# A change to a kernel

A Trainium2 kernel in raw Bass. Each change is traced through the code before it is run; then its result is given, and at the end why.

## The inputs

From the reference program:

~~~python
kernel_name = 'mk_seq_postln_d1_jaxref_r4_5dc73c'
_drawn_inputs = setup_inputs
def setup_inputs(seed: int=0):
    np.random.seed(seed)
    _w = jnp.asarray
    def _L0_attn_setup():
        import jax, jax.numpy as jnp
        import numpy as np
        B, L, D = (8, 1024, 256)
        key = jax.random.key(seed)
        k1, k2, k3, k4, k5 = jax.random.split(key, 5)
        s = 1.0 / np.sqrt(D)
        return {'x': jax.random.normal(k1, (B, L, D), dtype=jnp.float32), 'Wg': jax.random.uniform(k2, (1, D), dtype=jnp.float32, minval=-s, maxval=s), 'bg': jax.random.uniform(k3, (1,), dtype=jnp.float32, minval=-s, maxval=s), 'Wout': jax.random.uniform(k4, (D, D), dtype=jnp.float32, minval=-s, maxval=s), 'bout': jax.random.uniform(k5, (D,), dtype=jnp.float32, minval=-s, maxval=s)}
    _L0_attn_in = _L0_attn_setup()
    def _L0_ffn_setup():
        import jax, jax.numpy as jnp
        import numpy as np
        DIM = 256
        def _reference_tuple_inner(x, W_r, W_k, W_v, mu_r, mu_k):
            B, T, C = x.shape
            x_prev = jnp.concatenate([jnp.zeros((B, 1, C), x.dtype), x[:, :-1, :]], axis=1)
            xr = mu_r * x + (1.0 - mu_r) * x_prev
            xk = mu_k * x + (1.0 - mu_k) * x_prev
            r = jax.nn.sigmoid(jnp.einsum('btc,dc->btd', xr, W_r))
            k = jnp.einsum('btc,dc->btd', xk, W_k)
            k_act = jnp.square(jax.nn.relu(k))
            out = r * jnp.einsum('btc,dc->btd', k_act, W_v)
            new_state = x[:, -1, :]
            return (out, new_state)
        key = jax.random.key(seed)
        ks = jax.random.split(key, 6)
        B, T, C = (8, 512, DIM)
        x = jax.random.normal(ks[0], (B, T, C), dtype=jnp.float32)
        s = 1.0 / np.sqrt(C)
        W_r = jax.random.uniform(ks[1], (C, C), jnp.float32, -s, s)
        W_k = jax.random.uniform(ks[2], (C, C), jnp.float32, -s, s)
        W_v = jax.random.uniform(ks[3], (C, C), jnp.float32, -s, s)
        mu_r = jax.random.uniform(ks[4], (C,), jnp.float32)
        mu_k = jax.random.uniform(ks[5], (C,), jnp.float32)
        return {'x': x, 'W_r': W_r, 'W_k': W_k, 'W_v': W_v, 'mu_r': mu_r, 'mu_k': mu_k}
    _L0_ffn_in = _L0_ffn_setup()
    _d = {'L0_attn_x': _L0_attn_in['x'], 'L0_attn_Wg': _L0_attn_in['Wg'], 'L0_attn_bg': _L0_attn_in['bg'], 'L0_attn_Wout': _L0_attn_in['Wout'], 'L0_attn_bout': _L0_attn_in['bout'], 'L0_ffn_W_r': _L0_ffn_in['W_r'], 'L0_ffn_W_k': _L0_ffn_in['W_k'], 'L0_ffn_W_v': _L0_ffn_in['W_v'], 'L0_ffn_mu_r': _L0_ffn_in['mu_r'], 'L0_ffn_mu_k': _L0_ffn_in['mu_k']}
    _x0 = _d['L0_attn_x']
    _d['L0_attn_x'] = jax.random.normal(jax.random.fold_in(jax.random.key(seed), 1), (2, 2048, 256), dtype=_x0.dtype)
    del _x0
    return _d
def setup_inputs(seed=0):
    import zlib
    import numpy as np
    out = dict(_drawn_inputs(seed))
    spreads = {}
    factors = {'L0_ffn_W_r': 3.084, 'L0_ffn_mu_r': 6.452}
    for name, (base, spread) in spreads.items():
        noise = np.random.default_rng([zlib.crc32(name.encode()), seed]).standard_normal(out[name].shape)
        drawn = base * np.exp(spread * noise) if base else spread * noise
        out[name] = jnp.asarray(drawn.astype(out[name].dtype))
    for name, factor in factors.items():
        out[name] = (out[name] * factor).astype(out[name].dtype)
    return out
~~~

## The kernel

This version passes the check below. Lines that stand in the diff are not repeated here, as marked.

~~~python
from contextlib import ExitStack
import concourse.bass as bass
from concourse import mybir
P = 128
GROUP = 512
TILES = GROUP // P
ALU = mybir.AluOpType
ACT = mybir.ActivationFunctionType
F32 = mybir.dt.float32
# ... lines 10 to 16 stand in the diff
    def after(self, n=1):
        return Step(self.j + (self.b + n) // 2, (self.b + n) % 2)
    def count(self, each=1, part=None):
        return (self.j * 2 + self.b) * each + (each if part is None else part)
def build(nc, x, Wg, bg, WoutT, bout, WrT, WkT, WvT, mus, out):
    B, T, C = x.shape
    HALVES = C // P
    STEPS = B * T // GROUP
    assert B == 2 and C == 2 * P and T % GROUP == 0 and STEPS >= 6
    x_steps = x.rearrange("b (j k p) c -> b j p k c", p=P, k=TILES)
    out_steps = out.rearrange("b (j k p) c -> b j p k c", p=P, k=TILES)
    def rows(w):
        return w.rearrange("(h p) n -> p h n", p=P)
    with ExitStack() as ctx:
        def sb(name, shape, dtype=F32):
            return ctx.enter_context(nc.sbuf_tensor(name, shape, dtype))
        def psum(name, shape):
            return ctx.enter_context(nc.psum_tensor(name, shape, F32))
        def sem(name):
            return ctx.enter_context(nc.semaphore(name))
        wout = sb("wout", [P, HALVES, C])
        wk = sb("wk", [P, HALVES, C])
        wr = sb("wr", [P, HALVES, C])
        wv = sb("wv", [P, HALVES, C])
# ... lines 41 to 46 stand in the diff
        bout_parts = sb("bout_parts", [P, C], F32R)
        bout_hi = sb("bout_hi", [P, C], F32R)
        ones = sb("ones", [P, P], F32R)
        bg_col = sb("bg_col", [P, 1])
        mu = sb("mu", [P, 2, HALVES])
        one_minus_mu = sb("one_minus_mu", [P, 2, HALVES])
        ident = sb("ident", [P, P])
        minus_half = sb("minus_half", [P, TILES])
        minus_one = sb("minus_one", [P, TILES])
        eps = sb("eps", [P, TILES])
        settled_pool = sb("settled_pool", [P, 1])
        settled_dve = sb("settled_dve", [P, 1])
        x_tok = [sb(f"x_tok{b}", [P, TILES, C]) for b in range(2)]
        gated_x = [sb(f"gated_x{b}", [P, TILES, C]) for b in range(2)]
        gate = [sb(f"gate{b}", [P, 3, TILES]) for b in range(2)]
        decay = [sb(f"decay{b}", [P, GROUP]) for b in range(2)]
# ... lines 63 to 76 stand in the diff
        k_act = sb("k_act", [P, HALVES, GROUP])
        k_hi = sb("k_hi", [P, HALVES, GROUP], F32R)
        k_lo = sb("k_lo", [P, HALVES, GROUP], F32R)
        r_gate = sb("r_gate", [P, TILES, C])
        rv = sb("rv", [P, TILES, C])
        pair_yT_r = [psum(f"pair_yT_r{h}", [P, GROUP]) for h in range(2)]
        pair_gx_attn = [psum(f"pair_gx_attn{h}", [P, GROUP]) for h in range(2)]
# ... lines 84 to 90 stand in the diff
        s_mu = sem("s_mu")
        s_wk = sem("s_wk")
        s_wr = sem("s_wr")
        s_wv = sem("s_wv")
        s_ident = sem("s_ident")
        s_const = sem("s_const")
        s_zeros = sem("s_zeros")
        s_omm = sem("s_omm")
        s_bias_zero = sem("s_bias_zero")
        s_bias_hi = sem("s_bias_hi")
# ... lines 101 to 106 stand in the diff
        s_gate = sem("s_gate")
        s_one_minus = sem("s_one_minus")
        s_gx = sem("s_gx")
        s_decay_t = sem("s_decay_t")
        s_gx_t = sem("s_gx_t")
        s_decay = sem("s_decay")
        s_scan = sem("s_scan")
        s_hidden_hi = sem("s_hidden_hi")
        s_hidden_lo = sem("s_hidden_lo")
        s_attn = sem("s_attn")
        s_z1 = sem("s_z1")
        s_st1 = sem("s_st1")
        s_mom1 = sem("s_mom1")
        s_ln1 = sem("s_ln1")
        s_y = sem("s_y")
        s_yT = sem("s_yT")
        s_carry = sem("s_carry")
# ... lines 124 to 129 stand in the diff
        s_k_hi = sem("s_k_hi")
        s_k_lo = sem("s_k_lo")
        s_r = sem("s_r")
        s_sig = sem("s_sig")
        s_v = sem("s_v")
        s_rv = sem("s_rv")
        s_z2 = sem("s_z2")
        s_st2 = sem("s_st2")
# ... lines 138 to 143 stand in the diff
        def all_steps(engine, body):
            body(Step(0, 0), STEPS - 1)
            with engine.Fori(0, STEPS // 2 - 2) as i:
                body(Step(i, 1), 3)
# ... lines 148 to 153 stand in the diff
            return t[:, 2 * h:2 * h + 2, :].rearrange("p k c -> p (k c)")
        block = ctx.enter_context(nc.Block())
        @block.sync
        def _(sp):
            def load(step):
                if not starts(step, 2):
                    sp.wait_ge(s_dot, step.after(-2).count())
                    sp.wait_ge(s_gx, step.after(-2).count())
                    sp.wait_ge(s_z1, step.after(-2).count(2))
                sp.dma_start(x_tok[step.b][:, :, :], x_steps[step.b, step.j]).then_inc(s_x[step.b], 16)
            def store(step):
                sp.wait_ge(s_out, step.count())
                sp.dma_start(out_steps[step.b, step.j], out_tok[step.b][:, :, :]).then_inc(s_stored[step.b], 16)
            def body(step, to_come):
                if to_come >= 3:
                    load(step.after(3))
                if not starts(step, 1):
# ... lines 171 to 186 stand in the diff
            gp.memset(ident[:, :], 0.0).then_inc(s_const, 1)
            pool.wait_ge(s_const, 1)
            gp.affine_select(out=ident[:, :], in_=ident[:, :], compare_op=ALU.not_equal, fill=1.0, base=0,
                             pattern=[[-1, P]], channel_multiplier=1).then_inc(s_ident, 1)
# ... lines 191 to 196 stand in the diff
                    gp.tensor_tensor(hidden_lo[step.b][:, h, :], hidden[step.b][:, h, :], hidden_hi[step.b][:, h, :].bitcast(F32),
                                     ALU.subtract).then_inc(s_hidden_lo, 1)
            def scale_and_offset(n, s_small, s_moments, step):
                pool.wait_ge(s_moments, step.count())
                gp.tensor_tensor(norm[:, n, 0, :], moments[:, n, :, 1], eps[:, :], ALU.add).then_inc(s_small, 1)
                gp.tensor_tensor(norm[:, n, 1, :], moments[:, n, :, 0], minus_one[:, :], ALU.mult).then_inc(s_small, 1)
                pool.wait_ge(s_small, step.count(4, 2))
                gp.tensor_tensor(norm[:, n, 2, :], norm[:, n, 0, :], minus_half[:, :], ALU.pow).then_inc(s_small, 1)
# ... lines 205 to 225 stand in the diff
                    split_hidden(step.after(2))
# ... lines 227 to 255 stand in the diff
                if not starts(step, 2):
                    act.wait_ge(s_decay_t, step.after(-2).count())
                    act.wait_ge(s_gx_t, step.after(-2).count(2))
                sc.activation(gate[b][:, 1, :], gate[b][:, 0, :], ACT.Sigmoid, bias=bg_col[:, 0:1]).then_inc(s_gate, 1)
                act.wait_ge(s_gate, step.count())
                sc.activation(gate[b][:, 2, :], gate[b][:, 1, :], ACT.Identity, scale=-1.0, bias=1.0).then_inc(s_one_minus, 1)
                for k in range(TILES):
                    last = sc.activation(gated_x[b][:, k, :], x_tok[b][:, k, :], ACT.Copy, scale=gate[b][:, 1, k:k + 1])
                last.then_inc(s_gx, 1)
            def copy_decay(step):
                b = step.b
                act.wait_ge(s_decay_t, step.count())
# ... lines 268 to 274 stand in the diff
                    act.wait_ge(s_mix_r, step.after(-2).count(2))
                sc.activation(w[:, :, :, 0:1], w[:, :, :, GROUP:GROUP + 1], ACT.Copy).then_inc(s_carry, 1)
                act.wait_ge(s_carry, step.count())
# ... lines 278 to 286 stand in the diff
                    sc.activation(hidden_hi[step.b][:, h, :], hidden[step.b][:, h, :], ACT.Copy).then_inc(s_hidden_hi, 1)
            def norm1(step):
                act.wait_ge(s_ln1, step.count(4))
                for k in range(TILES):
                    sc.activation(y_tok[step.b][:, k, :], z1[:, k, :], ACT.Identity, scale=norm[:, 0, 2, k:k + 1],
                                  bias=norm[:, 0, 3, k:k + 1]).then_inc(s_y, 1)
            def relu_squared(step, h):
                act.wait_ge(s_k, step.count(2, h + 1))
                sc.activation(relu_k[:, h, :], pair_k_v[h][:, :], ACT.Relu).then_inc(s_relu, 1)
                act.wait_ge(s_relu, step.count(2, h + 1))
                sc.activation(k_act[:, h, :], relu_k[:, h, :], ACT.Square).then_inc(s_kact, 1)
                act.wait_ge(s_kact, step.count(2, h + 1))
                sc.activation(k_hi[:, h, :], k_act[:, h, :], ACT.Copy).then_inc(s_k_hi, 1)
            def r_sigmoid(step):
                for h in range(2):
# ... lines 302 to 308 stand in the diff
                if to_come >= 2:
                    copy_decay(step.after(2))
# ... lines 311 to 334 stand in the diff
            def gate_dot(step):
                b = step.b
                if not starts(step, 1):
                    dve.wait_ge(s_x[b], (step.j + b) * 16)
# ... lines 339 to 346 stand in the diff
                last.then_inc(s_dot, 1)
            def scan(step):
                b = step.b
                dve.wait_ge(s_decay, step.count())
                if not starts(step, 2):
                    dve.wait_ge(s_scan, step.after(-2).count(2))
                    dve.wait_ge(s_hidden_hi, step.after(-2).count(2))
                    dve.wait_ge(s_hidden_lo, step.after(-2).count(2))
                for h in range(HALVES):
                    dve.wait_ge(s_gx_t, step.count(2, h + 1))
                    v.tensor_tensor_scan(hidden[b][:, h, :], decay[b][:, :], pair_gx_attn[h][:, :],
                                         hidden[b][:, h, GROUP - 1:GROUP], ALU.mult, ALU.add).then_inc(s_scan, 1)
            def tile_stats(n, z, s_ready, s_st, s_mom, step):
                for k in range(TILES):
                    if k % 2 == 0:
                        dve.wait_ge(s_ready, step.count(2, k // 2 + 1))
                    last = v.bn_stats(stats[:, n, k, :], z[:, k, :])
                last.then_inc(s_st, 1)
                dve.wait_ge(s_st, step.count())
                v.tensor_copy(settled_dve[:, :], stats[:, n, 0, 0:1])
                for k in range(TILES):
                    last = v.bn_aggr(moments[:, n, k, :], stats[:, n, k, :])
                last.then_inc(s_mom, 1)
            def residual1(step, banks=pair_gx_attn):
                for h in range(2):
                    dve.wait_ge(s_attn, step.count(2, h + 1))
                    v.tensor_tensor(pair(z1, h), banks[h][:, :], pair(x_tok[step.b], h), ALU.add).then_inc(s_z1, 1)
# ... lines 374 to 384 stand in the diff
                for h in range(2):
# ... lines 386 to 396 stand in the diff
                if to_come >= 2:
# ... lines 398 to 404 stand in the diff
            for b in range(2):
                v.memset(hidden[b][:, :, GROUP - 1:GROUP], 0.0).then_inc(s_zeros, 1)
                v.memset(shifted[b][:, :, :, GROUP:GROUP + 1], 0.0).then_inc(s_zeros, 1)
            dve.wait_ge(s_gate_w, 32)
            gate_dot(Step(0, 0))
            gate_dot(Step(0, 1))
            dve.wait_ge(s_mu, 16)
            v.tensor_scalar(one_minus_mu[:, :, :], mu[:, :, :], -1.0, 1.0, ALU.mult, ALU.add).then_inc(s_omm, 1)
            dve.wait_ge(s_bout, 16 * 2)
            dve.wait_ge(s_bias_zero, 2)
            v.tensor_copy(bout_parts[0:1, :], bout_row[0:1, :]).then_inc(s_bias, 1)
            v.tensor_copy(bout_hi[LO_ROW:LO_ROW + 1, :], bout_row[LO_ROW:LO_ROW + 1, :]).then_inc(s_bias_hi, 1)
            dve.wait_ge(s_bias_hi, 1)
# ... lines 418 to 429 stand in the diff
            def transpose_gated(step):
                b = step.b
                pe.wait_ge(s_one_minus, step.count())
                if not starts(step, 2):
                    pe.wait_ge(s_decay, step.after(-2).count())
                for k in range(TILES):
                    last = t.transpose(decay_ps[b][:, k * P:(k + 1) * P],
                                       gate[b][:, 2, k:k + 1].to_broadcast([P, P]), ident[:, :])
                last.then_inc(s_decay_t, 1)
                pe.wait_ge(s_gx, step.count())
                if not starts(step, 2):
                    pe.wait_ge(s_z1, step.after(-1).count(2))
                if not starts(step, 1) and starts(step, 2):
                    pe.wait_ge(s_scan, 2)
                for h in range(HALVES):
                    for k in range(TILES):
                        last = t.transpose(pair_gx_attn[h][:, k * P:(k + 1) * P],
                                           gated_x[b][:, k, h * P:(h + 1) * P], ident[:, :])
                    last.then_inc(s_gx_t, 1)
            def token_product(banks, lhs, w, s_done):
                for h in range(2):
                    for k in (2 * h, 2 * h + 1):
                        for c in range(HALVES):
                            last = t.matmul(banks[h][:, (k % 2) * C:(k % 2 + 1) * C], lhs[:, c, k * P:(k + 1) * P],
                                            w[:, c, :], start=(c == 0), stop=(c == HALVES - 1))
                    last.then_inc(s_done, 1)
            def split_token_product(banks, x_hi, x_lo, w_hi, w_lo, s_done, bias=False):
                for h in range(2):
                    for k in (2 * h, 2 * h + 1):
                        columns = banks[h][:, (k % 2) * C:(k % 2 + 1) * C]
                        if bias:
                            t.matmul(columns, ones[:, :], bout_parts[:, :], start=True, stop=False)
                        for n, (x_part, w_part, c) in enumerate(
                                [(x, w, c) for c in range(HALVES) for x, w in ((x_lo, w_hi), (x_hi, w_lo), (x_hi, w_hi))]):
                            last = t.matmul(columns, x_part[:, c, k * P:(k + 1) * P], w_part[:, c, :],
                                            start=(n == 0 and not bias), stop=(n == 3 * HALVES - 1))
                    last.then_inc(s_done, 1)
            def attn(step, banks=pair_gx_attn):
# ... lines 468 to 520 stand in the diff
    import numpy as np
    import concourse.bacc as bacc
    from concourse.bass_utils import run_bass_kernel_spmd
    nc = bacc.Bacc("TRN2", target_bir_lowering=False, num_devices=1)
    arrays = {
        "x": L0_attn_x, "Wg": L0_attn_Wg, "bg": L0_attn_bg, "WoutT": np.transpose(L0_attn_Wout), "bout": L0_attn_bout,
        "WrT": np.transpose(L0_ffn_W_r), "WkT": np.transpose(L0_ffn_W_k), "WvT": np.transpose(L0_ffn_W_v),
        "mus": np.transpose(np.stack([L0_ffn_mu_k, L0_ffn_mu_r]).reshape(2, -1, P), (2, 0, 1)),
    }
    arrays = {n: np.ascontiguousarray(a) for n, a in arrays.items()}
    ins = [nc.dram_tensor(n, a.shape, mybir.dt.from_np(a.dtype), kind="ExternalInput").ap() for n, a in arrays.items()]
    out = nc.dram_tensor("out", arrays["x"].shape, F32, kind="ExternalOutput").ap()
    build(nc, *ins, out)
    ran = run_bass_kernel_spmd(nc, [arrays], core_ids=[0])
    return ran.results[0]["out"]
~~~

## The check

Each version is built for the chip and then run in the instruction-level simulator with its race detector on. The run must end, and the outputs must be finite and agree with the reference within bounds. A version can fail by a data race, a semaphore race, a deadlock, NaN or inf, wrong values, a read of memory that it has not written, or a refusal by the build. The simulator fills memory that was never written with NaN and refuses most reads of bytes that still belong to an earlier tile.

## Change 1, to the kernel above

~~~diff
--- before.py
+++ after.py
@@ -10,7 +10,7 @@
 F32R = mybir.dt.float32r
 EPS = 1e-5
 LO_ROW = 32
-WARM_UP = 16
+WARM_UP = (12, 4, 14)
 class Step:
     def __init__(self, j, b):
         self.j, self.b = j, b
@@ -41,6 +41,8 @@
         wg_rows = sb("wg_rows", [P, C])
         wout_hi = sb("wout_hi", [P, HALVES, C], F32R)
         wout_lo = sb("wout_lo", [P, HALVES, C], F32R)
+        wk_hi = sb("wk_hi", [P, HALVES, C], F32R)
+        wk_lo = sb("wk_lo", [P, HALVES, C], F32R)
         wv_hi = sb("wv_hi", [P, HALVES, C], F32R)
         wv_lo = sb("wv_lo", [P, HALVES, C], F32R)
         bout_row = sb("bout_row", [P, C])
@@ -63,14 +65,17 @@
         hidden = [sb(f"hidden{b}", [P, HALVES, GROUP]) for b in range(2)]
         y_tok = [sb(f"y_tok{b}", [P, TILES, C]) for b in range(2)]
         shifted = [sb(f"shifted{b}", [P, 2, HALVES, GROUP + 1]) for b in range(2)]
+        z2 = [sb(f"z2_{b}", [P, TILES, C]) for b in range(2)]
+        out_last = sb("out_last", [P, TILES, C])
         out_tok = [sb(f"out_tok{b}", [P, TILES, C]) for b in range(2)]
         dot_terms = sb("dot_terms", [P, 2, TILES, C])
         z1 = sb("z1", [P, TILES, C])
-        z2 = sb("z2", [P, TILES, C])
         stats = sb("stats", [P, 2, TILES, 6])
         moments = sb("moments", [P, 2, TILES, 2])
         norm = sb("norm", [P, 2, 4, TILES])
         mixed = sb("mixed", [P, 2, HALVES, GROUP])
+        mixed_hi = sb("mixed_hi", [P, HALVES, GROUP], F32R)
+        mixed_lo = sb("mixed_lo", [P, HALVES, GROUP], F32R)
         hidden_hi = [sb(f"hidden_hi{b}", [P, HALVES, GROUP], F32R) for b in range(2)]
         hidden_lo = [sb(f"hidden_lo{b}", [P, HALVES, GROUP], F32R) for b in range(2)]
         relu_k = sb("relu_k", [P, HALVES, GROUP])
@@ -84,7 +89,7 @@
         pair_k_v = [psum(f"pair_k_v{h}", [P, GROUP]) for h in range(2)]
         decay_ps = [psum(f"decay_ps{b}", [P, GROUP]) for b in range(2)]
         s_x = [sem(f"s_x{b}") for b in range(2)]
-        s_x_first = [sem(f"s_x_first{k}") for k in range(TILES)]
+        s_x_first = [sem(f"s_x_first{h}") for h in range(2)]
         s_gate_w = sem("s_gate_w")
         s_bout = sem("s_bout")
         s_wout = sem("s_wout")
@@ -101,6 +106,8 @@
         s_bias = sem("s_bias")
         s_wout_hi = sem("s_wout_hi")
         s_wout_lo = sem("s_wout_lo")
+        s_wk_hi = sem("s_wk_hi")
+        s_wk_lo = sem("s_wk_lo")
         s_wv_hi = sem("s_wv_hi")
         s_wv_lo = sem("s_wv_lo")
         s_dot = sem("s_dot")
@@ -124,6 +131,8 @@
         s_shift = sem("s_shift")
         s_mix_k = sem("s_mix_k")
         s_mix_r = sem("s_mix_r")
+        s_mixed_hi = sem("s_mixed_hi")
+        s_mixed_lo = sem("s_mixed_lo")
         s_k = sem("s_k")
         s_relu = sem("s_relu")
         s_kact = sem("s_kact")
@@ -138,6 +147,9 @@
         s_mom2 = sem("s_mom2")
         s_ln2 = sem("s_ln2")
         s_out = sem("s_out")
+        s_last_act = sem("s_last_act")
+        s_last_dve = sem("s_last_dve")
+        s_last_stored = [sem(f"s_last_stored{h}") for h in range(2)]
         s_stored = [sem(f"s_stored{b}") for b in range(2)]
         def starts(step, before):
             return isinstance(step.j, int) and 2 * step.j + step.b < before
@@ -148,6 +160,9 @@
                 body(Step(i, 1).after(1), 3)
             for n in range(STEPS - 3, STEPS):
                 body(Step(n // 2, n % 2), STEPS - 1 - n)
+        LAST = Step(STEPS // 2 - 1, 1)
+        def y_banks(to_come):
+            return pair_yT_r if to_come else pair_gx_attn
         def flat(t):
             return t[:, :, :].rearrange("p k c -> p (k c)")
         def pair(t, h):
@@ -171,16 +186,21 @@
                     store(step.after(-1))
             for b in range(2):
                 sp.sem_inc(s_stored[b], 16)
-            for k in range(TILES):
-                sp.dma_start(x_tok[0][:, k, :], x_steps[0, 0][:, k, :]).then_inc(s_x_first[k], 16)
+            for h in range(2):
+                sp.dma_start(x_tok[0][:, 2 * h:2 * h + 2, :], x_steps[0, 0][:, 2 * h:2 * h + 2, :]).then_inc(s_x_first[h], 16)
+            sp.dma_start(wout[:, :, :], rows(WoutT)).then_inc(s_wout, 16)
             load(Step(0, 1))
             sp.dma_start(wk[:, :, :], rows(WkT)).then_inc(s_wk, 16)
             sp.dma_start(wv[:, :, :], rows(WvT)).then_inc(s_wv, 16)
+            sp.dma_start(wr[:, :, :], rows(WrT)).then_inc(s_wr, 16)
             load(Step(1, 0))
             all_steps(sp, body)
-            store(Step(STEPS // 2 - 1, 1))
-            for b in range(2):
-                sp.wait_ge(s_stored[b], 16 * (STEPS // 2 + 1))
+            sp.wait_ge(s_last_dve, 1)
+            sp.dma_start(out_steps[LAST.b, LAST.j][:, 2:4, :], out_last[:, 2:4, :]).then_inc(s_last_stored[1], 16)
+            sp.wait_ge(s_stored[0], 16 * (STEPS // 2 + 1))
+            sp.wait_ge(s_stored[1], 16 * (STEPS // 2))
+            for h in range(2):
+                sp.wait_ge(s_last_stored[h], 16)
         @block.gpsimd
         def _(pool):
             gp = nc.gpsimd
@@ -191,6 +211,11 @@
             for tile, value in ((minus_half, -0.5), (minus_one, -1.0), (eps, EPS)):
                 gp.memset(tile[:, :], value).then_inc(s_const, 1)
             pool.wait_ge(s_const, 4)
+            def split_mixed(step):
+                for h in range(HALVES):
+                    pool.wait_ge(s_mixed_hi, step.count(2, h + 1))
+                    gp.tensor_tensor(mixed_lo[:, h, :], mixed[:, 0, h, :], mixed_hi[:, h, :].bitcast(F32),
+                                     ALU.subtract).then_inc(s_mixed_lo, 1)
             def split_hidden(step):
                 for h in range(HALVES):
                     pool.wait_ge(s_hidden_hi, step.count(2, h + 1))
@@ -205,21 +230,22 @@
                 pool.wait_ge(s_small, step.count(4, 3))
                 gp.tensor_tensor(norm[:, n, 3, :], norm[:, n, 1, :], norm[:, n, 2, :], ALU.mult).then_inc(s_small, 1)
             def residual2(step):
-                if not starts(step, 1):
-                    pool.wait_ge(s_out, step.after(-1).count())
                 for h in range(2):
                     pool.wait_ge(s_rv, step.count(2, h + 1))
-                    gp.tensor_tensor(pair(z2, h), pair(rv, h), pair(y_tok[step.b], h), ALU.add).then_inc(s_z2, 1)
+                    gp.tensor_tensor(pair(z2[step.b], h), pair(rv, h), pair(y_tok[step.b], h), ALU.add).then_inc(s_z2, 1)
             def norm2(step):
                 if not starts(step, 2):
                     pool.wait_ge(s_stored[step.b], step.j * 16 + 16)
                 pool.wait_ge(s_ln2, step.count(4, 4))
                 gp.tensor_tensor(settled_pool[:, :], norm[:, 1, 3, 0:1], norm[:, 1, 2, 0:1], ALU.mult)
                 for k in range(TILES):
-                    last = gp.tensor_scalar(out_tok[step.b][:, k, :], z2[:, k, :], norm[:, 1, 2, k:k + 1],
+                    last = gp.tensor_scalar(out_tok[step.b][:, k, :], z2[step.b][:, k, :], norm[:, 1, 2, k:k + 1],
                                             norm[:, 1, 3, k:k + 1], ALU.mult, ALU.add)
                 last.then_inc(s_out, 1)
             def body(step, to_come):
+                split_mixed(step)
+                if not starts(step, 1):
+                    residual2(step.after(-1))
                 if to_come >= 1:
                     scale_and_offset(0, s_ln1, s_mom1, step.after(1))
                 if to_come >= 2:
@@ -227,29 +253,19 @@
                 if not starts(step, 1):
                     scale_and_offset(1, s_ln2, s_mom2, step.after(-1))
                     norm2(step.after(-1))
-                residual2(step)
-            pool.wait_ge(s_wout_hi, 1)
-            gp.tensor_tensor(flat(wout_lo), flat(wout), flat(wout_hi).bitcast(F32), ALU.subtract).then_inc(s_wout_lo, 1)
-            split_hidden(Step(0, 0))
             scale_and_offset(0, s_ln1, s_mom1, Step(0, 0))
             split_hidden(Step(0, 1))
-            pool.wait_ge(s_wv_hi, 1)
-            gp.tensor_tensor(flat(wv_lo), flat(wv), flat(wv_hi).bitcast(F32), ALU.subtract).then_inc(s_wv_lo, 1)
             all_steps(pool, body)
-            last_step = Step(STEPS // 2 - 1, 1)
-            scale_and_offset(1, s_ln2, s_mom2, last_step)
-            norm2(last_step)
+            scale_and_offset(1, s_ln2, s_mom2, LAST)
         @block.scalar
         def _(act):
             sc = nc.scalar
+            sc.preload_act_table(ACT.Sigmoid)
             act.dma_start(wg_rows[:, :], Wg.to_broadcast([P, C])).then_inc(s_gate_w, 16)
             act.dma_start(bg_col[:, :], bg.rearrange("(a n) -> a n", a=1).to_broadcast([P, 1])).then_inc(s_gate_w, 16)
-            act.dma_start(wout[:, :, :], rows(WoutT)).then_inc(s_wout, 16)
             for row in (0, LO_ROW):
                 act.dma_start(bout_row[row:row + 1, :], bout.rearrange("(a n) -> a n", a=1)).then_inc(s_bout, 16)
             act.dma_start(mu[:, :, :], mus).then_inc(s_mu, 16)
-            act.dma_start(wr[:, :, :], rows(WrT)).then_inc(s_wr, 16)
-            sc.preload_act_table(ACT.Sigmoid)
             def gate_and_gated_x(step):
                 b = step.b
                 act.wait_ge(s_dot, step.count())
@@ -268,7 +284,7 @@
                 if not starts(step, 2):
                     act.wait_ge(s_scan, step.after(-2).count(2))
                 sc.activation(decay[b][:, :], decay_ps[b][:, :], ACT.Copy).then_inc(s_decay, 1)
-            def shift(step):
+            def shift(step, banks):
                 b = step.b
                 w = shifted[b]
                 if not starts(step, 2):
@@ -278,9 +294,16 @@
                 for h in range(HALVES):
                     act.wait_ge(s_yT, step.count(2, h + 1))
                     for n in range(2):
-                        last = sc.activation(w[:, n, h, 1:GROUP + 1], pair_yT_r[h][:, :], ACT.Copy,
+                        last = sc.activation(w[:, n, h, 1:GROUP + 1], banks[h][:, :], ACT.Copy,
                                              scale=one_minus_mu[:, n, h:h + 1])
                     last.then_inc(s_shift, 1)
+            def mixed_high(step):
+                for h in range(HALVES):
+                    act.wait_ge(s_mix_k, step.count(2, h + 1))
+                    sc.activation(mixed_hi[:, h, :], mixed[:, 0, h, :], ACT.Copy).then_inc(s_mixed_hi, 1)
+            def weight_high(w, w_hi, s_loaded, s_high):
+                act.wait_ge(s_loaded, 16)
+                sc.activation(flat(w_hi), flat(w), ACT.Copy).then_inc(s_high, 1)
             def hidden_high(step):
                 for h in range(HALVES):
                     act.wait_ge(s_scan, step.count(2, h + 1))
@@ -302,7 +325,8 @@
                     act.wait_ge(s_r, step.count(2, h + 1))
                     sc.activation(pair(r_gate, h), pair_yT_r[h][:, :], ACT.Sigmoid).then_inc(s_sig, 1)
             def body(step, to_come):
-                shift(step)
+                shift(step, y_banks(to_come))
+                mixed_high(step)
                 if to_come >= 2:
                     gate_and_gated_x(step.after(2))
                 relu_squared(step, 0)
@@ -311,24 +335,30 @@
                 relu_squared(step, 1)
                 if to_come >= 2:
                     hidden_high(step.after(2))
-                r_sigmoid(step)
                 if to_come >= 1:
                     norm1(step.after(1))
+                r_sigmoid(step)
             act.wait_ge(s_gate_w, 32)
             gate_and_gated_x(Step(0, 0))
             copy_decay(Step(0, 0))
-            act.wait_ge(s_wout, 16)
-            sc.activation(flat(wout_hi), flat(wout), ACT.Copy).then_inc(s_wout_hi, 1)
+            weight_high(wout, wout_hi, s_wout, s_wout_hi)
+            hidden_high(Step(0, 0))
             gate_and_gated_x(Step(0, 1))
             copy_decay(Step(0, 1))
-            hidden_high(Step(0, 0))
+            weight_high(wk, wk_hi, s_wk, s_wk_hi)
             hidden_high(Step(0, 1))
-            act.wait_ge(s_wv, 16)
-            sc.activation(flat(wv_hi), flat(wv), ACT.Copy).then_inc(s_wv_hi, 1)
+            weight_high(wv, wv_hi, s_wv, s_wv_hi)
             norm1(Step(0, 0))
             act.wait_ge(s_omm, 1)
             act.wait_ge(s_zeros, 4)
             all_steps(act, body)
+            act.wait_ge(s_ln2, LAST.count(4))
+            for k in (0, 1):
+                last = sc.activation(out_last[:, k, :], z2[LAST.b][:, k, :], ACT.Identity,
+                                     scale=norm[:, 1, 2, k:k + 1], bias=norm[:, 1, 3, k:k + 1])
+            last.then_inc(s_last_act, 1)
+            act.wait_ge(s_last_act, 1)
+            act.dma_start(out_steps[LAST.b, LAST.j][:, 0:2, :], out_last[:, 0:2, :]).then_inc(s_last_stored[0], 16)
         @block.vector
         def _(dve):
             v = nc.vector
@@ -339,8 +369,8 @@
                 if not starts(step, 2):
                     dve.wait_ge(s_gate, step.after(-2).count())
                 for k in range(TILES):
-                    if starts(step, 1):
-                        dve.wait_ge(s_x_first[k], 16)
+                    if starts(step, 1) and k % 2 == 0:
+                        dve.wait_ge(s_x_first[k // 2], 16)
                     last = v.tensor_tensor_reduce(out=dot_terms[:, b, k, :], in0=x_tok[b][:, k, :], in1=wg_rows[:, :],
                                                   scale=1.0, scalar=0.0, op0=ALU.mult, op1=ALU.add,
                                                   accum_out=gate[b][:, 0, k:k + 1])
@@ -374,11 +404,11 @@
             def split_k(step, h):
                 dve.wait_ge(s_k_hi, step.count(2, h + 1))
                 v.tensor_tensor(k_lo[:, h, :], k_act[:, h, :], k_hi[:, h, :].bitcast(F32), ALU.subtract).then_inc(s_k_lo, 1)
-            def mix(step):
+            def mix(step, banks):
                 for n, s_mix in ((0, s_mix_k), (1, s_mix_r)):
                     for h in range(HALVES):
                         dve.wait_ge(s_shift, step.count(2, h + 1))
-                        v.scalar_tensor_tensor(out=mixed[:, n, h, :], in0=pair_yT_r[h][:, :], scalar=mu[:, n, h:h + 1],
+                        v.scalar_tensor_tensor(out=mixed[:, n, h, :], in0=banks[h][:, :], scalar=mu[:, n, h:h + 1],
                                                in1=shifted[step.b][:, n, h, 0:GROUP], op0=ALU.mult,
                                                op1=ALU.add).then_inc(s_mix, 1)
             def gate_v(step):
@@ -386,11 +416,14 @@
                     dve.wait_ge(s_v, step.count(2, h + 1))
                     dve.wait_ge(s_sig, step.count(2, h + 1))
                     v.tensor_tensor(pair(rv, h), pair_k_v[h][:, :], pair(r_gate, h), ALU.mult).then_inc(s_rv, 1)
+            def weight_low(w, w_hi, w_lo, s_high, s_low):
+                dve.wait_ge(s_high, 1)
+                v.tensor_tensor(flat(w_lo), flat(w), flat(w_hi).bitcast(F32), ALU.subtract).then_inc(s_low, 1)
             def body(step, to_come):
                 if to_come >= 2:
                     gate_dot(step.after(2))
-                mix(step)
                 if to_come >= 1:
+                    mix(step, y_banks(to_come))
                     residual1(step.after(1))
                     tile_stats(0, z1, s_z1, s_st1, s_mom1, step.after(1))
                 split_k(step, 0)
@@ -398,7 +431,10 @@
                     scan(step.after(2))
                 split_k(step, 1)
                 if not starts(step, 1):
-                    tile_stats(1, z2, s_z2, s_st2, s_mom2, step.after(-1))
+                    before = step.after(-1)
+                    tile_stats(1, z2[before.b], s_z2, s_st2, s_mom2, before)
+                if to_come == 1:
+                    mix(step.after(1), y_banks(0))
                 gate_v(step)
             v.memset(bout_parts[:, :].bitcast(F32), 0.0).then_inc(s_bias_zero, 1)
             v.memset(ones[:, :].bitcast(F32), 1.0).then_inc(s_bias_zero, 1)
@@ -418,12 +454,28 @@
             v.tensor_tensor(bout_parts[LO_ROW:LO_ROW + 1, :], bout_row[LO_ROW:LO_ROW + 1, :],
                             bout_hi[LO_ROW:LO_ROW + 1, :].bitcast(F32), ALU.subtract).then_inc(s_bias, 1)
             dve.wait_ge(s_zeros, 4)
+            weight_low(wout, wout_hi, wout_lo, s_wout_hi, s_wout_lo)
             scan(Step(0, 0))
+            for h in range(HALVES):
+                dve.wait_ge(s_hidden_hi, h + 1)
+                v.tensor_tensor(hidden_lo[0][:, h, :], hidden[0][:, h, :], hidden_hi[0][:, h, :].bitcast(F32),
+                                ALU.subtract).then_inc(s_hidden_lo, 1)
             scan(Step(0, 1))
+            weight_low(wk, wk_hi, wk_lo, s_wk_hi, s_wk_lo)
             residual1(Step(0, 0), pair_k_v)
             tile_stats(0, z1, s_z1, s_st1, s_mom1, Step(0, 0))
+            weight_low(wv, wv_hi, wv_lo, s_wv_hi, s_wv_lo)
             all_steps(dve, body)
-            tile_stats(1, z2, s_z2, s_st2, s_mom2, Step(STEPS // 2 - 1, 1))
+            for h in range(2):
+                dve.wait_ge(s_rv, LAST.count(2, h + 1))
+                v.tensor_tensor(pair(z2[LAST.b], h), pair(rv, h), pair(y_tok[LAST.b], h), ALU.add).then_inc(s_z2, 1)
+            dve.wait_ge(s_ln2, LAST.after(-1).count(4, 2))
+            tile_stats(1, z2[LAST.b], s_z2, s_st2, s_mom2, LAST)
+            dve.wait_ge(s_ln2, LAST.count(4))
+            for k in (2, 3):
+                last = v.tensor_scalar(out_last[:, k, :], z2[LAST.b][:, k, :], norm[:, 1, 2, k:k + 1],
+                                       norm[:, 1, 3, k:k + 1], ALU.mult, ALU.add)
+            last.then_inc(s_last_dve, 1)
         @block.tensor
         def _(pe):
             t = nc.tensor
@@ -468,53 +520,69 @@
                 pe.wait_ge(s_hidden_hi, step.count(2))
                 pe.wait_ge(s_hidden_lo, step.count(2))
                 split_token_product(banks, hidden_hi[step.b], hidden_lo[step.b], wout_hi, wout_lo, s_attn, bias=True)
-            def transpose_y(step):
+            def transpose_y(step, banks):
                 pe.wait_ge(s_y, step.count(4))
-                if not starts(step, 1):
+                if banks is pair_yT_r and not starts(step, 1):
                     pe.wait_ge(s_sig, step.after(-1).count(2))
                 for h in range(HALVES):
                     for k in range(TILES):
-                        last = t.transpose(pair_yT_r[h][:, k * P:(k + 1) * P],
+                        last = t.transpose(banks[h][:, k * P:(k + 1) * P],
                                            y_tok[step.b][:, k, h * P:(h + 1) * P], ident[:, :])
                     last.then_inc(s_yT, 1)
             def k_product(step):
-                pe.wait_ge(s_mix_k, step.count(2))
-                if not starts(step, 1):
+                if starts(step, 1):
+                    pe.wait_ge(s_wk_hi, 1)
+                    pe.wait_ge(s_wk_lo, 1)
+                else:
                     pe.wait_ge(s_rv, step.after(-1).count(2))
+                for c in range(HALVES):
+                    pe.wait_ge(s_mixed_hi, step.count(2, c + 1))
+                    for h in range(HALVES):
+                        for w_part in (wk_lo, wk_hi):
+                            t.matmul(pair_k_v[h][:, :], w_part[:, c, h * P:(h + 1) * P], mixed_hi[:, c, :],
+                                     start=(c == 0 and w_part is wk_lo), stop=False)
+                pe.wait_ge(s_mixed_lo, step.count(2))
                 for h in range(HALVES):
                     for c in range(HALVES):
-                        last = t.matmul(pair_k_v[h][:, :], wk[:, c, h * P:(h + 1) * P], mixed[:, 0, c, :],
-                                        start=(c == 0), stop=(c == HALVES - 1))
+                        last = t.matmul(pair_k_v[h][:, :], wk_hi[:, c, h * P:(h + 1) * P], mixed_lo[:, c, :],
+                                        start=False, stop=(c == HALVES - 1))
                     last.then_inc(s_k, 1)
             def r_product(step):
+                if starts(step, 1):
+                    pe.wait_ge(s_wr, 16)
                 pe.wait_ge(s_mix_r, step.count(2))
                 token_product(pair_yT_r, mixed[:, 1], wr, s_r)
             def v_product(step):
+                if starts(step, 1):
+                    pe.wait_ge(s_wv_hi, 1)
+                    pe.wait_ge(s_wv_lo, 1)
                 pe.wait_ge(s_k_hi, step.count(2))
                 pe.wait_ge(s_k_lo, step.count(2))
                 split_token_product(pair_k_v, k_hi, k_lo, wv_hi, wv_lo, s_v)
             def body(step, to_come):
-                transpose_y(step)
                 if to_come >= 1:
+                    transpose_y(step, pair_yT_r)
                     attn(step.after(1))
                 k_product(step)
                 if to_come >= 2:
                     transpose_gated(step.after(2))
                 r_product(step)
+                if to_come == 1:
+                    transpose_y(step.after(1), y_banks(0))
                 v_product(step)
+            def keep_warm(n):
+                for _ in range(n):
+                    t.matmul(pair_yT_r[0][:, 0:P], ident[:, :], ident[:, :], start=True, stop=True)
             pe.wait_ge(s_ident, 1)
-            for _ in range(WARM_UP):
-                t.matmul(pair_k_v[0][:, 0:P], ident[:, :], ident[:, :], start=True, stop=True)
+            keep_warm(WARM_UP[0])
             transpose_gated(Step(0, 0))
+            keep_warm(WARM_UP[1])
             pe.wait_ge(s_wout_hi, 1)
             pe.wait_ge(s_wout_lo, 1)
             pe.wait_ge(s_bias, 2)
+            attn(Step(0, 0), pair_k_v)
             transpose_gated(Step(0, 1))
-            attn(Step(0, 0), pair_k_v)
-            pe.wait_ge(s_wk, 16)
-            pe.wait_ge(s_wr, 16)
-            pe.wait_ge(s_wv_hi, 1)
-            pe.wait_ge(s_wv_lo, 1)
+            keep_warm(WARM_UP[2])
             all_steps(pe, body)
 def kernel(L0_attn_x, L0_attn_Wg, L0_attn_bg, L0_attn_Wout, L0_attn_bout, L0_ffn_W_r, L0_ffn_W_k, L0_ffn_W_v,
            L0_ffn_mu_r, L0_ffn_mu_k):
~~~

### Trace

**1. The diff in order.**
- `WARM_UP` becomes three counts.
- New SBUF: `wk_hi/lo`, `mixed_hi/lo`, `out_last`, a second `z2`.
- `s_x_first` shrinks to two; seven semaphore names are added.
- `LAST` and `y_banks` are added: the final step's yT lies in `pair_gx_attn`.
- SP: load order, and step 7's output in two halves.
- Pool: adds `split_mixed`; `residual2` moves one body later and loses its `s_out` wait; the prologue shrinks.
- ACT: `mixed_high`, `weight_high`, `norm1` before `r_sigmoid`, a final half.
- DVE: `weight_low`, step 0's `hidden_lo`, early `mix(7)`, the final residual and half.
- PE: split `k_product`, weight waits moved, new warm-up and prologue order.

**2. Geometry and space.** STEPS = 2·2048/512 = 8. Bodies run 0; 1 to 4 in the loop; then 5, 6, 7 with `to_come` 2, 1, 0. SBUF growth is 2+2+4+4+4+4 = 20 KiB. Large tiles sum to about 166 KiB, below 208. PSUM still has eight banks.

**3. Startup loads.** Each `s_x_first[h]` gets 16, and `gate_dot` waits on it at k = 0 and k = 2. wout, wk and wv are awaited by `weight_high`; the DVE low part waits for the matching high semaphore. PE waits for wk and wv parts and for wr under `starts(step, 1)`, before their first use. All covered.

**4. Prologue: can it cycle?** PE now runs `attn(0)` before `transpose_gated(1)`. `attn(0)` needs hidden_hi and hidden_lo at 2. ACT does `hidden_high(0)` before `gate_and_gated_x(0,1)`; DVE does `scan(0)` and then hidden_lo before `scan(1)`. Nothing there needs step 1's transposes. `weight_low(wout)` waits for ACT's copy, whose ACT predecessors need only step 0's gate and decay transpose. `weight_low(wk)` waits for ACT after `copy_decay(1)`, which needs PE's `transpose_gated(1)`, after `attn(0)`. No cycle.

**5. Two engines increment `s_hidden_lo`.** DVE gives 1 and 2, Pool gives 3 onward. Could Pool meet PE's wait for 2? Pool first runs `scale_and_offset(0, ..., Step(0,0))`, needing `s_mom1`, hence z1(0), hence `attn(0)`, already past that wait. The increments are ordered.

**6. Warm-up bank.** `keep_warm` writes `pair_yT_r[0]` columns 0 to 127. The first reader, `shift(0)`, waits for `s_yT`, set after PE's own later transposes. Matmuls complete in program order, per the Trainium skill's TensorE page.

**7. k_product.** Each `pair_k_v[h]` is a separate bank, starts only at c = 0 with `wk_lo`, and stops at c = 1 with `mixed_lo`. Per h, six matmuls give lo·hi + hi·hi + hi·lo, each 512 columns, one bank. Reuse waits for `s_rv` of the previous step; in step 0 the residual read precedes `mix` on DVE, and `s_mixed_hi` follows from that. Operands are F32R written by ACT and Pool in the same form as hidden_hi and hidden_lo.

**8. Reuse of mixed, mixed_hi, mixed_lo.** `mix(s+1)` waits for `s_shift(s+1)`, ACT for `s_yT(s+1)`, and PE issues that transpose after `k_product(s)` and `r_product(s)`. `k_product(s)` waited for both parts, so ACT's and Pool's reads are over too. For mix(7) the transpose sits after `r_product(6)` in body 6: the same chain. The chain holds for every step.

**9. Step 7's yT in `pair_gx_attn`.** Does residual1(7) still read the bank? `transpose_y(7)` waits for `s_y` = 32, from `norm1(7)`, from `s_ln1(7)`, from the statistics of z1(7), so both reads ended. `transpose_y(7)` skips the `s_sig` wait, and `r_product(7)` overwrites `pair_yT_r`, which `r_sigmoid(6)` reads. However, PE first passes `k_product(7)`, whose wait is `s_rv` for step 6 = 14, and `gate_v(6)` waited for `s_sig(6)`. That line closes it.

**10. Cycle around step 6?** DVE: mix(6), residual1(7), split_k, stats2(5), mix(7), gate_v(6). mix(7) needs shift(7), at the head of ACT body 7, after `norm1(7)` and `r_sigmoid(6)`. These need Pool's `scale_and_offset(0,7)` (after residual2(5), whose rv is old) and `r_product(6)`. PE issues `transpose_y(7)` before `v_product(6)`; nothing before it needs gate_v(6). ACT's relu(7) waits for `k_product(7)`, needing mixed_lo(7) from Pool body 7. Pool body 6 ends with norm2(5), fed by stats2(5), which precedes mix(7). It drains.

**11. Delayed residual2.** Pool body s reads rv(s-1) and y_tok(s-1).
- rv: `gate_v(s)` comes after `tile_stats(1, ...)` waiting for `s_z2` of s-1.
- y_tok[b]: `norm1(s+1)` overwrites step s-1's slot and waits for `s_ln1(s+1)`, which Pool produces after `residual2(s-1)` in that body.
- z2[b]: norm2(s-2) reads before residual2(s). In between, Pool waits for `s_mom2(s-1)`, which depends on `s_z2(s-1)`, an increment issued after norm2(s-2). GpSimd is FIFO and each core keeps its own partitions here, so the old reads are past. DVE's write of z2[1] in step 7 follows its wait for `s_z2` = 14, from residual2(6), after norm2(5).

**12. Shared moments, stats and norm.** The removed `s_out` wait also ordered these. For s ≤ 6, Pool's residual2(s) follows scale_and_offset(1, s-1), so DVE's wait on `s_z2` covers moments. For 7 the residual is on DVE, and `s_ln2` ≥ `LAST.after(-1).count(4, 2)` = 26 says both readers of moments(6) finished; bn_aggr(6) lies behind that too. Norm rows 2 and 3: Pool waits for `s_small` = 30, increments issued after norm2(6), before overwriting row 2; 31 precedes row 3. Closed.

**13. Tail.** `s_z2` reaches 15 and 16 from DVE after 14 was awaited. ACT and DVE both wait for `s_ln2` = 32, then write disjoint k of `out_last`. ACT waits for `s_last_act` before its DMA, SP for `s_last_dve`. `s_stored[0]` = 16 + 4·16 = 80 and `s_stored[1]` = 16 + 3·16 = 64 match the final waits; each last half has its own semaphore. norm2 covers steps 0 to 6 and store(6) runs in SP body 7.

**14. ACT reorder.** `norm1(s+1)` before `r_sigmoid(s)` needs `s_ln1(s+1)`, from residual1(s+1) on DVE and `attn(s+1)`, which precedes `r_product(s)` on PE. No dependence on `s_sig(s)` appears.

**15. Weighing.** No fault stands. The riskiest new access is `r_product(7)` writing `pair_yT_r` without its own sigmoid wait, closed by `pe.wait_ge(s_rv, step.after(-1).count(2))` in `k_product`. Next is Pool's reuse of z2 and norm, which rests on Pool's waits for increments that follow from its instructions issued after `norm2`. The forecast is a pass.

Verdict before the run: it passes the check (chance of passing: 87 in 100).

### Result

The version passed the check.

## Why change 1 passed

A near version failed with a data race:

~~~text
RaceCondition: Single-core race (core 0)
WRITE(out_tok1) without proper synchronization with prior op READ(out_tok1) that updates s_stored1 to 64, but this WRITE only waited on s_stored1 >= 48. The prior op is SDMA packets on HWDGE queue of SP (qSPDynamicHW) engines 0,1,2,3,4,5,6,7,8,9,10,11,12,13,14,15 (#18 on engine 0).
Prior Instruction I-131 :  SP DMACopy wait:S[s_out]>=6 out=[dt.float32@out_set+786432:[[256, 128], [32768, 4], [1, 256]]] in=[dt.float32@out_tok1_set:[[1024, 128], [256, 4], [1, 256]]] queue=qSPDynamicHW mode=Copy oob_is_err=True cce_op=AluOpType.bypass single_packet=False ant_dge_precooked=True  update:S[s_stored1]+=16
[cut]
~~~

From that version to this one:

~~~diff
--- before.py
+++ after.py
@@ -67,4 +67,5 @@
         shifted = [sb(f"shifted{b}", [P, 2, HALVES, GROUP + 1]) for b in range(2)]
         z2 = [sb(f"z2_{b}", [P, TILES, C]) for b in range(2)]
+        out_last = sb("out_last", [P, TILES, C])
         out_tok = [sb(f"out_tok{b}", [P, TILES, C]) for b in range(2)]
         dot_terms = sb("dot_terms", [P, 2, TILES, C])
@@ -196,5 +197,5 @@
             all_steps(sp, body)
             sp.wait_ge(s_last_dve, 1)
-            sp.dma_start(out_steps[LAST.b, LAST.j][:, 2:4, :], out_tok[LAST.b][:, 2:4, :]).then_inc(s_last_stored[1], 16)
+            sp.dma_start(out_steps[LAST.b, LAST.j][:, 2:4, :], out_last[:, 2:4, :]).then_inc(s_last_stored[1], 16)
             sp.wait_ge(s_stored[0], 16 * (STEPS // 2 + 1))
             sp.wait_ge(s_stored[1], 16 * (STEPS // 2))
@@ -354,9 +355,9 @@
             act.wait_ge(s_ln2, LAST.count(4))
             for k in (0, 1):
-                last = sc.activation(out_tok[LAST.b][:, k, :], z2[LAST.b][:, k, :], ACT.Identity,
+                last = sc.activation(out_last[:, k, :], z2[LAST.b][:, k, :], ACT.Identity,
                                      scale=norm[:, 1, 2, k:k + 1], bias=norm[:, 1, 3, k:k + 1])
             last.then_inc(s_last_act, 1)
             act.wait_ge(s_last_act, 1)
-            act.dma_start(out_steps[LAST.b, LAST.j][:, 0:2, :], out_tok[LAST.b][:, 0:2, :]).then_inc(s_last_stored[0], 16)
+            act.dma_start(out_steps[LAST.b, LAST.j][:, 0:2, :], out_last[:, 0:2, :]).then_inc(s_last_stored[0], 16)
         @block.vector
         def _(dve):
@@ -473,5 +474,5 @@
             dve.wait_ge(s_ln2, LAST.count(4))
             for k in (2, 3):
-                last = v.tensor_scalar(out_tok[LAST.b][:, k, :], z2[LAST.b][:, k, :], norm[:, 1, 2, k:k + 1],
+                last = v.tensor_scalar(out_last[:, k, :], z2[LAST.b][:, k, :], norm[:, 1, 2, k:k + 1],
                                        norm[:, 1, 3, k:k + 1], ALU.mult, ALU.add)
             last.then_inc(s_last_dve, 1)
~~~

The easiest place to break is the output buffer of step 7. The store of step 5 reads `out_tok[1]` and raises `s_stored[1]` from 48 to 64. No compute engine waits for 64: the last `norm2` on that slot is step 5's, whose `pool.wait_ge(s_stored[step.b], step.j * 16 + 16)` asks for 48.

The kernel before the change called `norm2(last_step)`, where the same line asked for 3·16 + 16 = 64. The change drops that call and lets ACT and DVE write the halves. Their `s_ln2` waits say nothing about the store.

The near version wrote those halves into `out_tok[LAST.b]`. Its message names I-131, which waits for `s_out` >= 6 (step 5) and updates `s_stored1` to 64, against a write covered only to 48. The write is likely the ACT or DVE one; the message does not print it.

The line `out_last = sb("out_last", [P, TILES, C])`, with both writers and both DMAs moved to it, gives bytes that no earlier store reads. ACT waits for `s_last_act` and SP for `s_last_dve` before sending. SP's wait for 64 comes only after its last DMA is issued and protects no writer.

The deciding rule comes from the message and the Trainium skill's DMA page: only the full completion count shows that a DMA has finished.

The trace in hindsight. The forecast was right. One detail of step 7 is false: it says the operands are written by ACT and Pool, but `wk_lo` is written by DVE in `weight_low`. PE waits for `s_wk_lo` in step 0, so the conclusion stands. The other steps' conclusions hold. Step 13 came nearest to the real risk: it found `out_last` written in disjoint k and counted 80 and 64, which recount correctly. It did not ask why the buffer is separate, or note that removing `norm2(last_step)` removed the only compute-side wait for 64 on `s_stored[1]`. Step 15 named `r_product(7)` as riskiest instead; its wait for `s_rv` = 14 does close that access. The pass agrees with steps 9 to 12 on the reuse of `pair_yT_r`, z2, moments and norm, in the simulator only; a chip was not run. No step leaned on left-out lines.

To carry over. When the last iteration's output write moves to other engines, list the waits in the removed call and check that each new writer still waits for the earlier store's full count, or writes a buffer that no earlier store reads.
